# A change to a kernel

A Trainium2 kernel in raw Bass for eight cores. Each change is traced through the code before it is run; then its result is given, and at the end why.

## The inputs

From the reference program:

~~~python
kernel_name = 'mk_conv_seq_d1_conv_nchw256_4ce75c'
_drawn_inputs = setup_inputs
def setup_inputs(seed: int = 0):
    np.random.seed(seed)
    _w = jnp.asarray
    def _rec_inputs():
        import jax
        import jax.numpy as jnp
        _gk = jax.random.key(seed)
        x = -0.0002928 + 1 * jax.random.normal(jax.random.fold_in(_gk, 1), (4, 256, 64, 64), jnp.float32)
        return x
    x = _rec_inputs()
    def _L0_conv_setup():
        import jax, jax.numpy as jnp
        import numpy as np
        EPS = 1e-05
        key = jax.random.key(seed)
        ks = jax.random.split(key, 6)
        B, C, H, W = (4, 256, 64, 64)
        Cr = C // 4
        return {'x': jax.random.normal(ks[0], (B, C, H, W), dtype=jnp.float32), 'gamma': jax.random.normal(ks[1], (1,), dtype=jnp.float32), 'w1': jax.random.normal(ks[2], (Cr, C), dtype=jnp.float32) * 0.05, 'b1': jax.random.normal(ks[3], (Cr,), dtype=jnp.float32) * 0.05, 'w2': jax.random.normal(ks[4], (C, Cr), dtype=jnp.float32) * 0.05, 'b2': jax.random.normal(ks[5], (C,), dtype=jnp.float32) * 0.05}
    _L0_conv_all = _L0_conv_setup()
    _L0_conv_in = {k: v for k, v in _L0_conv_all.items() if k in ('gamma', 'w1', 'b1', 'w2', 'b2', )}
    del _L0_conv_all
    return {
        "x": x,
        "L0_conv_gamma": _L0_conv_in["gamma"],
        "L0_conv_w1": _L0_conv_in["w1"],
        "L0_conv_b1": _L0_conv_in["b1"],
        "L0_conv_w2": _L0_conv_in["w2"],
        "L0_conv_b2": _L0_conv_in["b2"],
    }
def setup_inputs(seed=0):
    import zlib
    import numpy as np
    out = dict(_drawn_inputs(seed))
    spreads = {}
    factors = {'L0_conv_w1': 3.122}
    for name, (base, spread) in spreads.items():
        noise = np.random.default_rng([zlib.crc32(name.encode()), seed]).standard_normal(out[name].shape)
        drawn = base * np.exp(spread * noise) if base else spread * noise
        out[name] = jnp.asarray(drawn.astype(out[name].dtype))
    for name, factor in factors.items():
        out[name] = (out[name] * factor).astype(out[name].dtype)
    return out
~~~

## The kernel

This version passes the check below. Parts that the changes do not touch are left out, as marked.

~~~python
import math
from collections import namedtuple
from contextlib import ExitStack
import numpy as np
import concourse.bass as bass
from concourse import mybir
F32 = mybir.dt.float32
F16 = mybir.dt.float16
I32 = mybir.dt.int32
ALU = mybir.AluOpType
ACT = mybir.ActivationFunctionType
AX = mybir.AxisListType
CORES = 8
P = 128
BLK = 512
TPB = BLK // P
RING = 4
# ... lines 18 to 21 left out
EPS = 1e-5
# ... lines 23 to 27 left out
Tile = namedtuple("Tile", "k kind row blk t v acc first last o kept taken pair bank before")
GROUP = 2
PAIR_TILES = 2
def block_order(NB):
    QB = NB // 2
    columns = [b for i in range(QB) for b in (i, QB + i)]
    return [columns[1], columns[0]] + columns[2:]
def tile_order(NB, NT, CH, slots):
    QB, QT = NB // 2, NT // 2
    tiles, accs = [], []
# ... lines 38 to 42 left out
    def add(kind, row, blk, t, pv=False, first=False, last=False, kept=(), taken=(), pair=None):
        nonlocal v, o
        other = kind == "other"
        k = len(tiles)
        bank = k % RING if own0 is None else (k - own0) % (RING - 1)
        tiles.append(Tile(k, kind, row, blk, t, v if pv else None, len(accs) if pv else None, first, last,
                          o if other else None, kept, taken, pair, bank, holds.get(bank)))
        holds[bank] = tiles[-1]
# ... lines 51 to 53 left out
    for g in range((NT - QT) // GROUP):
        for blk in columns if g else block_order(NB):
            inside = [c for c in range((blk - QB) * TPB, (blk - QB + 1) * TPB) if c >= 0]
            for t in range(GROUP):
                taken = tuple((c, unit[c, g]) for c in inside if c < g * GROUP)
                later = sorted({c // PAIR_TILES for c in inside if c >= (g + 1) * GROUP})
                kept = list(zip(later, sorted(free.pop() for _ in later)))
                unit.update({(g * GROUP + t, pair): slot for pair, slot in kept})
                add("other", QT + g * GROUP + t, blk, t, blk < QB, t == 0, t == GROUP - 1, kept=tuple(kept), taken=taken)
            if blk < QB:
                accs.append(blk)
            for c in inside:
                if c < g * GROUP:
# ... lines 67 to 72 left out
    for p in range(len(pairs) + 1):
        if p < len(pairs):
            i, j = pairs[p]
            for t in range(TPB):
                add("direct", i * TPB + t, j, t, True, t == 0, t == TPB - 1, pair=p)
            accs.append(j)
        if p >= 1:
            i, j = pairs[p - 1]
            for t in range(TPB):
                add("flip", j * TPB + t, i, t, True, t == 0, t == TPB - 1, pair=p - 1)
            accs.append(i)
    own0 = len(tiles)
    for i in range(QB):
        for t in range(TPB):
            add("direct", i * TPB + t, i, t, True, t == 0, t == TPB - 1)
        accs.append(i)
    return tiles, accs
def attention_gate_kernel(nc, xt, xq, gamma, w1t, b1, w2t, b2, out):
    NB, _, _, C = xt.shape
    N = NB * BLK
    NT = N // P
    QB, QT = NB // 2, NT // 2
    NQ = N // 2
    R = w1t.shape[1]
    CH = C // P
    assert CH == 2 and NB == 8 and GROUP == 2
    KEEP_SLOTS = 32
    KEEP_COLS = PAIR_TILES * P
    tiles, accs = tile_order(NB, NT, CH, KEEP_SLOTS)
    prepared = block_order(NB)
    place = {b: idx for idx, b in enumerate(prepared)}
    TILES = len(tiles)
    by_v = [tile for tile in tiles if tile.v is not None]
    others = [tile for tile in tiles if tile.o is not None]
    ends = {tile.k: tile for tile in by_v if tile.last}
    keeping = {tile.k: n for n, tile in enumerate(tile for tile in tiles if tile.kept)}
    OTHERS = len(others)
    PER_GROUP = GROUP * NB
# ... lines 111 to 115 left out
    BY_ACT = 3
# ... lines 117 to 120 left out
    for tile in by_v:
        if tile.v >= len(by_v) - Z_LATE:
            continue
        z_copy[tile.v] = tile.t % Z_COPIES
        z_prior[tile.v] = newest.get((tile.blk, z_copy[tile.v]))
        newest[tile.blk, z_copy[tile.v]] = tile.v
    def column(row):
        return place[row // TPB] * TPB + row % TPB
    with ExitStack() as ctx:
        def sb(name, shape, dt):
            return ctx.enter_context(nc.sbuf_tensor(name, shape, dt))
        def sem(name):
            return ctx.enter_context(nc.semaphore(name))
        xh = sb("xh", [P, NT, CH, P], F16)
        xl = sb("xl", [P, NT, CH, P], F16)
        xTh = sb("xTh", [P, NT, C], F16)
        xTl = sb("xTl", [P, NT, C], F16)
        store = sb("store", [P, EXP_SLOTS, BLK], F32)
        x_in = store[:, 0:NB * TPB * C // BLK, :].rearrange("p s n -> p (s n)").rearrange("p (i t c) -> p i t c", i=NB, t=TPB)
# ... lines 140 to 144 left out
        s_wide = weight[:, 0:QB * BLK // 2].bitcast(F16).rearrange("p (i t j) -> p i t j", i=QB, t=TPB)
        found = cacc[:].rearrange("p k n -> p (k n)").bitcast(F16).rearrange("p (t k j) -> p t k j", t=NT, k=CH)
        zsum = sb("zsum", [P, Z_COPIES, NQ], F32)
        shift = sb("shift", [P, NQ], F16)
        TURN_SLOTS = 3
        keep = sb("keep", [P, KEEP_SLOTS, KEEP_COLS], F32)
        xTn = keep[:, 0:TURN_SLOTS * TPB * C // KEEP_COLS, :].rearrange("p s n -> p (s n)").rearrange(
            "p (u t c) -> p u t c", u=TURN_SLOTS, t=TPB)
# ... lines 153 to 160 left out
        identh = sb("identh", [P, P], F16)
# ... lines 162 to 165 left out
        stats = sb("stats", [P, NT, 6], F32)
        mv = sb("mv", [P, NT, 2], F32)
        ve = sb("ve", [P, NT], F32)
        half = sb("half", [P, NT], F32)
        r0 = sb("r0", [P, NT], F32)
        r1 = sb("r1", [P, NT], F32)
        r2 = sb("r2", [P, NT], F32)
        r3 = sb("r3", [P, NT], F32)
        rs = sb("rs", [P, NT], F32)
        offset = sb("offset", [P, BY_ACT * TPB], F32)
        negm = sb("negm", [P, TPB], F32)
        d1 = sb("d1", [P, NT], F32)
        scol = sb("scol", [P, NT], F32)
        nbias = sb("nbias", [P, NT], F32)
        vmin = sb("vmin", [P, 1], F32)
        low = sb("low", [1, 1], F32)
        flag = sb("flag", [1, 1], I32)
        smax = sb("smax", [P, NB], F32)
        srow = sb("srow", [P, NT], F32)
        z_part = sb("z_part", [P, 2, GROUP, NB], F32)
        z_row = sb("z_row", [P, 2, GROUP], F32)
        rz_row = sb("rz_row", [P, 2, GROUP], F32)
# ... lines 188 to 190 left out
        w_pair = sb("w_pair", [P, NT, 2], F16)
# ... lines 192 to 209 left out
        ps = ctx.enter_context(nc.psum_tensor("ps", [P, 8, BLK], F32))
        ACC = RING
        SIDE = RING - 1
        SUM_BANK, MIN_BANK = 7, 6
        W_COL, H_COL, Z_COL = TPB, TPB + NT, TPB + NT + 1
        def side_bank(i):
            return SIDE if i < QB - 1 else 1
        def acc_bank(n):
            return ACC + CH * (n % 2)
        passed = sem("passed")
        x_ld = [sem(f"x_ld{i}") for i in range(NB)]
        par_in = sem("par_in")
        consts = sem("consts")
        par_done = sem("par_done")
        st_done = sem("st_done")
# ... lines 225 to 244 stand in the diff
        turned_ps = sem("turned_ps")
        wide_ps = sem("wide_ps")
        shift_across = [sem(f"shift_across{i}") for i in range(1, QB)]
        shift_done = sem("shift_done")
# ... lines 249 to 252 left out
        mx_s = sem("mx_s")
        mx_done = sem("mx_done")
        mx_chain = sem("mx_chain")
# ... lines 256 to 260 left out
        mx_free = sem("mx_free")
# ... lines 262 to 294 left out
        ez_done = sem("ez_done")
        y_ld = [sem(f"y_ld{j}") for j in range(QB)]
        y_done = sem("y_done")
# ... lines 298 to 305 stand in the diff
            i = tile.o // GROUP + BY_ACT
# ... lines 307 to 314 stand in the diff
            return z_added[v % E_SLOTS], 16 * (v // E_SLOTS + 1)
        def wait_apart(eng, *waits):
            for s, value in waits:
                eng.wait_ge(s, value)
            eng.sem_inc(passed, 1)
        z_wide = e_ring[:, by_v[-1].v % E_SLOTS, :]
        def copies_by(tile):
            if tile.pair is not None:
                return len(keeping) + tile.pair * TPB + tile.t + 1
            return len(keeping) + PAIRS * TPB + tile.blk * (TPB - 1) + min(tile.t + 1, TPB - 1)
        def cols(blk):
            return slice(blk * BLK, (blk + 1) * BLK)
        def channels(x, k, row, n):
            return x[:, row:row + n, k, :]
        def wide(frm):
            return frm.rearrange("p (t j) -> p t j", j=P)
        @block.sync
        def _(sp):
            for i, b in enumerate(prepared):
                sp.dma_start(x_in[:, i], xt[b]).then_inc(x_ld[i], 16)
            sp.dma_start(w1T[:], w1t.rearrange("(k p) r -> p k r", p=P)).then_inc(par_in, 16)
            sp.dma_start(w2T[:], w2t).then_inc(par_in, 16)
            sp.dma_start(b1c[:], b1.rearrange("(r a) -> r a", a=1)).then_inc(par_in, 16)
# ... lines 338 to 348 stand in the diff
                                           s_wide[:, i - 1].rearrange("p t j -> p (t j)")).then_inc(shift_across[i - 2], 16)
                wait_apart(sp, (xTl_done, i + 1))
                sp.dma_start_transpose(xl[:, n:n + TPB].rearrange("p t k j -> p (t k) j"),
                                       xTl[:, n:n + TPB, :].rearrange("p t c -> p (t c)")).then_inc(xl_across[i - 2], 16)
            wait_apart(sp, (w_done, OTHERS))
            for j in range(QB):
                sp.dma_start(y[:, j], xq[j]).then_inc(y_ld[j], 16)
            for j in range(QB):
                for k in range(CH):
                    wait_apart(sp, (y_done, j * CH + k + 1))
                    sp.dma_start(out[j][:, k], y[:, j, k]).then_inc(y_out, 16)
            sp.wait_ge(y_out, 16 * CH * QB)
        @block.gpsimd
        def _(pool):
# ... lines 363 to 365 left out
            nc.gpsimd.memset(ones16[:], 1.0).then_inc(consts, 1)
            nc.gpsimd.memset(zones[:], float(2.0 ** -Z_DOWN)).then_inc(consts, 1)
            nc.gpsimd.memset(zones16[:], float(2.0 ** -Z_DOWN)).then_inc(consts, 1)
# ... lines 369 to 400 stand in the diff
                wait_apart(pool, (e_done, v + 1), prior)
# ... lines 402 to 430 stand in the diff
                                                scale=rs[:, n:n + 1])
                last.then_inc(norm_act, 1)
# ... lines 433 to 445 stand in the diff
                act.wait_ge(xs_ps, 1)
# ... lines 447 to 466 stand in the diff
                pair, slot = tile.kept[0]
                n = len(tile.kept)
                a = (pair * PAIR_TILES % TPB) * P
# ... lines 470 to 472 left out
                nc.scalar.copy(to, frm).then_inc(copy_done, 1)
            def row_exps(tile):
# ... lines 475 to 480 left out
                elif tile.o < PER_GROUP:
                    act.wait_ge(*normalised(tile.o // 2))
                if g >= 2 and tile.o % PER_GROUP == 0:
                    act.wait_ge(zrow_done, g - 1)
                n = column(tile.row)
                nc.scalar.activation(store[:, tile.o % EXP_SLOTS, :], ps[:, tile.bank, :], ACT.Exp,
                                     bias=nbias[:, n:n + 1], scale=float(2.0 ** (-2 * XS)),
                                     accum_out=z_part[:, g % 2, tile.t, tile.blk:tile.blk + 1]).then_inc(row_exp, 1)
            def keep_scores(tile):
                act.wait_ge(s_ready, tile.k + 1)
                act.wait_ge(sub_done, tile.v + 1)
                if tile.pair is not None:
                    nc.scalar.copy(s_mem[:, tile.pair % 2, tile.t, :], ps[:, tile.bank, :]).then_inc(copy_done, 1)
                elif tile.t < TPB - 1:
                    later = slice((tile.t + 1) * P, BLK)
                    nc.scalar.copy(s_mem[:, tile.blk % 2, tile.t, later], ps[:, tile.bank, later]).then_inc(copy_done, 1)
# ... lines 497 to 503 left out
                    act.wait_ge(*added(v - E_SLOTS))
                nc.scalar.activation(e_ring[:, v % E_SLOTS, :], t_ring[:, v % EXPONENTS, :], ACT.Exp).then_inc(e_done, 1)
            def high_weight(j):
# ... lines 507 to 515 stand in the diff
                    exps(tile.v)
                if tile.kind == "other":
                    row_exps(tile)
# ... lines 519 to 525 stand in the diff
                if 0 <= tile.k - (OWN0 - 2 * NB) < NB:
                    high_weight(tile.k - (OWN0 - 2 * NB))
                if tile.k == OWN0 + 2:
                    act.wait_ge(wcol_ps, 1)
                    nc.scalar.copy(w_pair[:, :, 0], ps[:, SIDE, W_COL:W_COL + NT]).then_inc(wh_done, 1)
            act.wait_ge(zb_done, QB)
            act.wait_ge(el_done, by_v[-1].v + 1)
            nc.scalar.copy(z_wide, ps[:, side_bank(QB - 1), :]).then_inc(zw_done, 1)
# ... lines 534 to 541 left out
        def _(dve):
            count = [0]
            def chained(ins):
# ... lines 545 to 551 left out
                last.then_inc(st_done, 1)
            def variances(i):
                dve.wait_ge(st_done, i + 1)
# ... lines 555 to 564 stand in the diff
                dve.wait_ge(ve_done, n + 1)
                chained(nc.vector.tensor_tensor(r1[:, s], r0[:, s], r0[:, s], ALU.mult))
                chained(nc.vector.tensor_tensor(r2[:, s], r1[:, s], ve[:, s], ALU.mult))
                chained(nc.vector.tensor_scalar(r3[:, s], r2[:, s], -0.5 * 2 ** XS, 1.5 * 2 ** XS, ALU.mult, ALU.add))
                chained(nc.vector.tensor_tensor(rs[:, s], r3[:, s], r0[:, s], ALU.mult))
            def tokens(to, i):
                for t in range(TPB):
                    n = i * TPB + t
                    last = nc.vector.tensor_scalar(to[:, t, :], x_in[:, i, t, :], mv[:, n, 0:1], rs[:, n:n + 1],
# ... lines 574 to 602 stand in the diff
            chained(nc.vector.reciprocal(d1[:], ve[:]))
            nc.vector.tensor_scalar(nbias[:], d1[:], C * EPS, ES * math.log(2.0) - C, ALU.mult, ALU.add)
            nc.vector.tensor_scalar(scol[:], d1[:], -C * EPS, C - ES * math.log(2.0), ALU.mult, ALU.add)
            dve.wait_ge(vminT, 1)
            nc.vector.tensor_reduce(low[:], ps[0:1, MIN_BANK, 0:P], AX.X, ALU.min).then_inc(fchain, 1)
            dve.wait_ge(fchain, 1)
            nc.vector.tensor_scalar(flag[:], low[:], VAR_SAFE, None, ALU.is_lt).then_inc(flag_done, 1)
            wait_apart(dve, (flag_done, 1))
            search = dve.alloc_register("search_dve")
# ... lines 612 to 624 stand in the diff
                        dve.wait_ge(mx_turn, i)
                        dve.wait_ge(mx_xh, i)
                    tokens(searched, i).then_inc(mx_norm, 1)
# ... lines 628 to 653 stand in the diff
                nc.vector.tensor_copy(s_wide[:, i], scol[:, n:n + TPB].unsqueeze(2).broadcast_to([P, TPB, P])
                                      ).then_inc(wide_done, 1)
            def sub(tile):
                dve.wait_ge(s_ready, tile.k + 1)
                if tile.o is not None and tile.o < PER_GROUP and tile.t == 0:
                    dve.wait_ge(*((shift_across[tile.blk - 1], 16) if tile.blk else (shift_done, 1)))
                if tile.v >= EXPONENTS:
                    dve.wait_ge(e_done, tile.v - EXPONENTS + 1)
                nc.vector.scalar_tensor_tensor(t_ring[:, tile.v % EXPONENTS, :], ps[:, tile.bank, :], float(2.0 ** (-2 * XS)),
                                               shift[:, cols(tile.blk)], ALU.mult, ALU.subtract).then_inc(sub_done, 1)
            def low_part(v):
# ... lines 665 to 667 left out
                nc.vector.tensor_tensor(el_ring[:, v % RING, :], e_ring[:, v % E_SLOTS, :], eh_ring[:, v % RING, :],
                                        ALU.subtract).then_inc(el_done, 1)
            def add_context(tile):
                n, bank = tile.acc, acc_bank(tile.acc)
                dve.wait_ge(pv_done, tile.v + 1)
                to = cacc[:, :, cols(tile.blk)]
                if n < QB:
                    nc.vector.tensor_copy(to, ps[:, bank:bank + CH, :]).then_inc(acc_done, 1)
                else:
                    dve.wait_ge(acc_done, n)
                    nc.vector.tensor_tensor(to, to, ps[:, bank:bank + CH, :], ALU.add).then_inc(acc_done, 1)
            def row_sums(g):
                dve.wait_ge(row_exp, (g + 1) * PER_GROUP)
                nc.vector.tensor_reduce(z_row[:, g % 2, :], z_part[:, g % 2], AX.X, ALU.add).then_inc(zrow_done, 1)
# ... lines 682 to 684 left out
            def add_weight(tile):
                g = tile.o // PER_GROUP
                to = weight[:, cols(tile.blk)]
# ... lines 688 to 690 left out
                if g == 0 and tile.t == 0:
                    nc.vector.tensor_scalar(to, frm, rz_row[:, 0, 0:1], None, ALU.mult).then_inc(w_done, 1)
                else:
                    nc.vector.scalar_tensor_tensor(to, frm, rz_row[:, g % 2, tile.t:tile.t + 1], to, ALU.mult, ALU.add
                                                   ).then_inc(w_done, 1)
            def whole_sums(i):
                for s in range(Z_COPIES):
                    dve.wait_ge(*added(newest[i, s]))
                nc.vector.tensor_tensor(zsum[:, 0, cols(i)], zsum[:, 0, cols(i)], zsum[:, 1, cols(i)], ALU.add
                                        ).then_inc(zt_done, 1)
            def own_sums(i):
# ... lines 702 to 704 left out
                nc.vector.tensor_scalar(rz_pair[:, 0, :], rz[:], float(2.0 ** (ZS - Z_DOWN)), None, ALU.mult).then_inc(rchain, 1)
                dve.wait_ge(rchain, 3 * i + 2)
                nc.vector.scalar_tensor_tensor(rz_pair[:, 1, :], rz[:], float(2.0 ** (ZS - Z_DOWN)), rz_pair[:, 0, :],
                                               ALU.mult, ALU.subtract).then_inc(rchain, 1)
# ... lines 709 to 714 left out
            def normalise_context(i):
# ... lines 716 to 723 left out
                for k in range(CH):
                    to = cacc[:, k, cols(i)]
                    nc.vector.scalar_tensor_tensor(to, to, float(2.0 ** -(XS + ZS)), by, ALU.mult, ALU.mult,
                                                   accum_out=csum[:, k, i:i + 1]).then_inc(cn_done, 1)
            def last_context():
                dve.wait_ge(pv_done, by_v[-1].v + 1)
                for k in range(CH):
                    nc.vector.scalar_tensor_tensor(t_ring[:, k, :], ps[:, acc_bank(len(accs) - 1) + k, :], float(2.0 ** -(XS + ZS)),
                                                   z_wide, ALU.mult, ALU.mult,
                                                   accum_out=csum[:, k, QB:QB + 1]).then_inc(cn_done, 1)
            def low_weight(j):
# ... lines 735 to 743 stand in the diff
                if tile is not None and tile.v is not None:
                    sub(tile)
                after = k - LAG - OWN0
# ... lines 747 to 750 left out
                if waiting is not None:
                    low_part(waiting)
                waiting = tile.v if tile is not None else None
# ... lines 754 to 763 stand in the diff
                w = k - PAIR0 + OTHERS if tile is None or tile.o is None else tile.o
                if 0 <= w - W_LAG < OTHERS:
                    add_weight(others[w - W_LAG])
                if w % PER_GROUP == 0 and 1 <= w // PER_GROUP <= GROUPS:
                    row_sums(w // PER_GROUP - 1)
                if 0 <= k - 1 - (OWN0 - 2 * NB) < NB:
                    low_weight(k - 1 - (OWN0 - 2 * NB))
                if k == OWN0 + 3:
                    dve.wait_ge(wh_done, 1)
                    nc.vector.tensor_tensor(w_pair[:, :, 1], ps[:, SIDE, W_COL:W_COL + NT], w_pair[:, :, 0], ALU.subtract
                                            ).then_inc(wp_done, 1)
                if k == OWN0 + TPB + CH:
                    dve.wait_ge(o_ps, 1)
                    nc.vector.tensor_reduce(osum[:], ps[:, SIDE, 0:2 * CH].rearrange("p (k a) -> p k a", k=CH),
                                            AX.X, ALU.add).then_inc(gchain, 1)
# ... lines 779 to 781 left out
                    nc.vector.scalar_tensor_tensor(base[:], osum[:], float(2.0 ** -XS), xsum[:], ALU.mult, ALU.add
# ... lines 783 to 791 left out
            nc.vector.tensor_reduce(ctot[:], csum[:, :, 0:QB], AX.X, ALU.add).then_inc(gchain, 1)
            dve.wait_ge(gchain, 3)
            nc.vector.tensor_tensor(pool_in[:], ctot[:], base[:], ALU.add).then_inc(pin_done, 1)
            last_context()
            dve.wait_ge(cn_done, (QB + 1) * CH)
            to = cacc[:, :, cols(QB - 1)]
            nc.vector.tensor_tensor(to, to, t_ring[:], ALU.add).then_inc(cn_last, 1)
            dve.wait_ge(ez_done, CH)
            nc.vector.tensor_scalar(ez1[:], ez[:], 1.0, None, ALU.add).then_inc(gchain, 1)
# ... lines 801 to 804 left out
            nc.vector.tensor_scalar(gcw[:], cw[:], gam[:], None, ALU.mult).then_inc(gchain, 1)
            dve.wait_ge(gchain, 6)
            for j in range(QB):
# ... lines 808 to 810 left out
                for k in range(CH):
                    nc.vector.scalar_tensor_tensor(y[:, j, k, :], cacc[:, k, cols(j)], gcw[:, k:k + 1], y[:, j, k, :],
                                                   ALU.mult, ALU.add).then_inc(y_done, 1)
        @block.tensor
        def _(pe):
            def sums_x(i):
                pe.wait_ge(x_ld[i], 16)
                for t in range(0, TPB, CH):
                    last = nc.tensor.matmul(ps[0:1, SUM_BANK, :], ones[:], x_in[:, i, t:t + CH, :].rearrange("p t c -> p (t c)"),
                                            start=(i == 0 and t == 0), stop=(i == NB - 1 and t == TPB - CH))
# ... lines 821 to 829 stand in the diff
                before = tile.before
                if before is None:
                    return
                if before.kind == "other":
                    pe.wait_ge(row_exp, before.o + 1)
                if before.kept:
                    pe.wait_ge(copy_done, keeping[before.k] + 1)
                if before.kind == "direct":
# ... lines 838 to 866 stand in the diff
                    kept = [keep[:, unit, :] for _, unit in tile.taken]
                    copies = sum(1 for at in keeping if at < tile.k - tile.o % PER_GROUP)
                else:
                    kept = [s_mem[:, tile.blk % 2, u, :] for u in range(tile.t if tile.pair is None else 0)]
                    copies = copies_by(tile) - (tile.t < TPB - 1)
                new = len(kept) * P
                if new < BLK:
                    for k in range(CH):
                        for a, c in ((xh, xh), (xh, xl), (xl, xh)):
                            last = nc.tensor.matmul(wide(ps[:, slot, new:]), a[:, tile.row, k, :],
                                                    channels(c, k, tile.blk * TPB + len(kept), TPB - len(kept)),
                                                    start=(k == 0 and a is xh and c is xh), stop=(k == CH - 1 and a is xl))
                if kept:
                    pe.wait_ge(copy_done, copies)
                for i, scored in enumerate(kept):
                    last = nc.tensor.transpose(ps[:, slot, i * P:(i + 1) * P], scored[:, tile.t * P:(tile.t + 1) * P], identf[:])
                last.then_inc(s_ready, 1)
# ... lines 884 to 890 left out
            def context(tile):
                bank = acc_bank(tile.acc)
                pe.wait_ge(el_done, tile.v + 1)
# ... lines 894 to 905 stand in the diff
                                                start=(tile.first and a is xTh and c is eh_ring),
                                                stop=(tile.last and c is el_ring))
                last.then_inc(pv_done, 1)
# ... lines 909 to 928 left out
            def spread_sums(i):
                pe.wait_ge(rz_done, i + 1)
                for t in range(TPB):
                    for a in range(2):
                        last = nc.tensor.matmul(ps[:, side_bank(i), t * P:(t + 1) * P], rz_wide[:, a, t, :], identh[:],
                                                start=(a == 0), stop=(a == 1))
                last.then_inc(zb_done, 1)
            def weight_columns():
                pe.wait_ge(wl_cast, NB)
                pe.wait_ge(sub_done, tiles[OWN0 - 1].v + 1)
                for t in range(NT):
# ... lines 940 to 943 left out
            def other_sums(k, part):
                pe.wait_ge(wp_done, 1)
                o = 2 * k
                for t in range(part * QT, (part + 1) * QT):
                    nc.tensor.matmul(ps[:, SIDE, o:o + 2], xTh[:, t, k * P:(k + 1) * P], w_pair[:, t, :],
                                     start=(t == 0), stop=False)
                    nc.tensor.matmul(ps[:, SIDE, o:o + 1], xTl[:, t, k * P:(k + 1) * P], w_pair[:, t, 0:1],
                                     start=False, stop=(t == NT - 1))
            def token_sums():
                for k in range(CH):
                    for t in range(CH):
                        last = nc.tensor.matmul(ps[:, SIDE, 2 * CH + k:2 * CH + k + 1], x_row[0:1, t, k * P:(k + 1) * P],
                                                ones[0:1, :], start=(t == 0), stop=(t == CH - 1))
# ... lines 957 to 980 stand in the diff
                    for k in range(CH):
                        for t in range(TPB):
                            last = nc.tensor.transpose(ps[:, ACC + k, t * P:(t + 1) * P], searched[:, t, k * P:(k + 1) * P],
                                                       identf[:])
                    last.then_inc(mx_turn, 1)
                with pe.Fori(0, NT) as r:
                    for u in range(QB):
                        pe.wait_ge(mx_free, 1)
                        pe.sem_inc(mx_free, -1)
                        for j in range(2):
                            for k in range(CH):
# ... lines 992 to 1001 stand in the diff
                    if tiles[k].kind == "flip":
                        flipped(tiles[k])
                    else:
                        scores(tiles[k])
# ... lines 1006 to 1010 left out
                done = tiles[k - LAG] if k >= LAG else None
# ... lines 1012 to 1039 left out
def kernel(x, L0_conv_gamma, L0_conv_w1, L0_conv_b1, L0_conv_w2, L0_conv_b2):
# ... lines 1041 to 1043 left out
    B, C, H, W = x.shape
    N = H * W
    NB, QB, CH = N // BLK, N // BLK // 2, C // P
# ... lines 1047 to 1054 left out
    for core in range(CORES):
        b, h = divmod(core, CORES // B)
        tokens = np.roll(x[b].reshape(C, N), -h * (N // 2), axis=1)
        xt = np.ascontiguousarray(tokens.reshape(C, NB, TPB, P).transpose(1, 3, 2, 0))
# ... lines 1059 to 1069 left out
~~~

## The check

Each version is built for the chip and then run in the instruction-level simulator with its race detector on. The run must end, and the outputs must be finite and agree with the reference within bounds. A version can fail by a data race, a semaphore race, a deadlock, NaN or inf, wrong values, a read of memory that it has not written, or a refusal by the build. The simulator fills memory that was never written with NaN and refuses most reads of bytes that still belong to an earlier tile.

## Change 1, to the kernel above

~~~diff
--- before.py
+++ after.py
@@ -225,20 +225,17 @@
         ag_done = sem("ag_done")
         ve_done = sem("ve_done")
         pow_done = sem("pow_done")
-        rs_done = sem("rs_done")
         rs_pool = sem("rs_pool")
         pchain = sem("pchain")
         norm_act = sem("norm_act")
         norm_done = sem("norm_done")
-        xTh_act = sem("xTh_act")
-        xTh_pool = sem("xTh_pool")
+        xTh_done = sem("xTh_done")
         xTl_done = sem("xTl_done")
         xs_ps = sem("xs_ps")
         xsum_done = sem("xsum_done")
         xrow_done = sem("xrow_done")
-        xh_done = sem("xh_done")
         xl_done = sem("xl_done")
-        xh_across = [sem(f"xh_across{i}") for i in range(2, NB)]
+        xh_across = [sem(f"xh_across{i}") for i in range(NB)]
         xl_across = [sem(f"xl_across{i}") for i in range(2, NB)]
         dchain = sem("dchain")
         wide_done = sem("wide_done")
@@ -298,8 +295,8 @@
         cn_last = sem("cn_last")
         y_out = sem("y_out")
         block = ctx.enter_context(nc.Block())
-        CHUNKS = [0, 1, 2, 4, 6, 8]
-        ACT_CASTS = BY_ACT + 1
+        CHUNKS = [0, 1, 2, 3, 5, 8]
+        POOL_ROOTS = 3
         def prepares(tile):
             if tile.o is None or tile.o >= PER_GROUP or tile.t != GROUP - 1:
                 return 0
@@ -307,8 +304,6 @@
             return i if BY_ACT < i < NB else 0
         def normalised(i):
             return (norm_act, i + 1) if i < BY_ACT else (norm_done, i - BY_ACT + 1)
-        def cast(i):
-            return (xTh_act, i + 1) if i < ACT_CASTS else (xTh_pool, i - ACT_CASTS + 1)
         def chunk(n):
             return slice(CHUNKS[n] * TPB, CHUNKS[n + 1] * TPB)
         def added(v):
@@ -338,11 +333,13 @@
             with nc.allow_non_contiguous_dma(reason="a few hundred bytes"):
                 sp.dma_start(b2c[:], b2.rearrange("(k p) -> p k", p=P)).then_inc(par_in, 16)
             sp.dma_start(gam[:], gamma.rearrange("(a g) -> a g", a=1).broadcast_to([P, 1])).then_inc(par_in, 16)
-            for i in range(2, NB):
+            for i in range(NB):
                 n = prepared[i] * TPB
-                wait_apart(sp, cast(i))
+                wait_apart(sp, (xTh_done, i + 1))
                 sp.dma_start_transpose(xh[:, n:n + TPB].rearrange("p t k j -> p (t k) j"),
-                                       xTh[:, n:n + TPB, :].rearrange("p t c -> p (t c)")).then_inc(xh_across[i - 2], 16)
+                                       xTh[:, n:n + TPB, :].rearrange("p t c -> p (t c)")).then_inc(xh_across[i], 16)
+                if i < 2:
+                    continue
                 if i - 1 < QB:
                     wait_apart(sp, (wide_done, i))
                     sp.dma_start_transpose(shift[:, cols(i - 1)].rearrange("p (t j) -> p t j", t=TPB),
@@ -369,32 +366,35 @@
             pool.wait_ge(consts, 6)
             nc.gpsimd.affine_select(out=identf[:], in_=identf[:], compare_op=ALU.not_equal, fill=1.0, base=0,
                                     pattern=[[-1, P]], channel_multiplier=1).then_inc(consts, 1)
+            def guarded(n):
+                pool.wait_ge(ag_done, CHUNKS[n + 1])
+                s = chunk(n)
+                nc.gpsimd.tensor_scalar(ve[:, s], mv[:, s, 1], EPS, None, ALU.add).then_inc(ve_done, 1)
             def power(n):
                 pool.wait_ge(ve_done, n + 1)
                 s = chunk(n)
                 nc.gpsimd.tensor_tensor(r0[:, s], ve[:, s], half[:, s], ALU.pow).then_inc(pow_done, 1)
             def roots(n):
-                s, one = chunk(n), slice(CHUNKS[n] * TPB, (CHUNKS[n] + 1) * TPB)
+                s, first = chunk(n), 5 * n
+                if n:
+                    pool.wait_ge(rs_pool, n)
                 pool.wait_ge(pow_done, n + 1)
                 nc.gpsimd.tensor_tensor(r1[:, s], r0[:, s], r0[:, s], ALU.mult).then_inc(pchain, 1)
-                nc.gpsimd.tensor_scalar(negm[:], mv[:, one, 0], -1.0, None, ALU.mult).then_inc(pchain, 1)
-                pool.wait_ge(pchain, 1)
+                nc.gpsimd.tensor_scalar(negm[:], mv[:, s, 0], -1.0, None, ALU.mult).then_inc(pchain, 1)
+                pool.wait_ge(pchain, first + 1)
                 nc.gpsimd.tensor_tensor(r2[:, s], r1[:, s], ve[:, s], ALU.mult).then_inc(pchain, 1)
-                pool.wait_ge(pchain, 3)
+                pool.wait_ge(pchain, first + 3)
                 nc.gpsimd.tensor_scalar(r3[:, s], r2[:, s], -0.5 * 2 ** XS, 1.5 * 2 ** XS, ALU.mult, ALU.add).then_inc(pchain, 1)
-                pool.wait_ge(pchain, 4)
+                pool.wait_ge(pchain, first + 4)
                 nc.gpsimd.tensor_tensor(rs[:, s], r3[:, s], r0[:, s], ALU.mult).then_inc(pchain, 1)
-                pool.wait_ge(pchain, 5)
-                nc.gpsimd.tensor_tensor(offset[:, one], negm[:], rs[:, one], ALU.mult).then_inc(rs_pool, 1)
-            def high_transposed(i):
-                wait_apart(pool, normalised(i))
-                n = prepared[i] * TPB
-                nc.gpsimd.tensor_copy(xTh[:, n:n + TPB, :], xTn[:, i % TURN_SLOTS]).then_inc(xTh_pool, 1)
-            def low_transposed(i):
-                wait_apart(pool, cast(i))
-                n = prepared[i] * TPB
-                nc.gpsimd.tensor_tensor(xTl[:, n:n + TPB, :], xTn[:, i % TURN_SLOTS], xTh[:, n:n + TPB, :], ALU.subtract
-                                        ).then_inc(xTl_done, 1)
+                pool.wait_ge(pchain, first + 5)
+                nc.gpsimd.tensor_tensor(offset[:, s], negm[:], rs[:, s], ALU.mult).then_inc(rs_pool, 1)
+            def low_transposed(i, tiles=range(TPB)):
+                wait_apart(pool, (xTh_done, i + 1))
+                for t in tiles:
+                    n = prepared[i] * TPB + t
+                    nc.gpsimd.tensor_tensor(xTl[:, n, :], xTn[:, i % TURN_SLOTS, t, :], xTh[:, n, :], ALU.subtract
+                                            ).then_inc(xTl_done, 1)
             def add_sums(tile):
                 v = tile.v
                 prior = (z_zero, 1) if z_prior[v] is None else added(z_prior[v])
@@ -402,29 +402,29 @@
                 nc.gpsimd.dma_start(zsum[:, z_copy[v], cols(tile.blk)], e_ring[:, v % E_SLOTS, :], accum_op=ALU.add
                                     ).then_inc(z_added[v % E_SLOTS], 16)
             nc.gpsimd.memset(zsum[:], 0.0).then_inc(z_zero, 1)
-            power(0)
-            power(1)
+            for n in range(POOL_ROOTS):
+                guarded(n)
+                power(n)
+                roots(n)
             low_transposed(0)
-            power(2)
-            roots(2)
-            low_transposed(1)
+            guarded(3)
             power(3)
+            low_transposed(1, range(0, 2))
+            guarded(4)
+            low_transposed(1, range(2, TPB))
             low_transposed(2)
             power(4)
-            low_transposed(3)
             for tile in tiles:
                 if tile.v in z_copy:
                     add_sums(tile)
                 if prepares(tile):
-                    if prepares(tile) >= ACT_CASTS:
-                        high_transposed(prepares(tile))
                     low_transposed(prepares(tile))
         @block.scalar
         def _(act):
             act.wait_ge(consts, 7)
             nc.scalar.copy(identh[:], identf[:]).then_inc(par_done, 1)
             def normalise(i):
-                act.wait_ge(*((rs_done, i + 1) if i < 2 else (rs_pool, 1)))
+                act.wait_ge(rs_pool, i + 1)
                 for t in range(TPB):
                     n = i * TPB + t
                     last = nc.scalar.activation(xTn[:, i, t, :], x_in[:, i, t, :], ACT.Identity, bias=offset[:, n:n + 1],
@@ -433,13 +433,9 @@
             def high_transposed(i):
                 act.wait_ge(*normalised(i))
                 n = prepared[i] * TPB
-                nc.scalar.copy(xTh[:, n:n + TPB, :], xTn[:, i % TURN_SLOTS]).then_inc(xTh_act, 1)
-            def high(i):
-                act.wait_ge(turned_ps, 2 * i + 1)
-                for k in range(CH):
-                    nc.scalar.copy(channels(xh, k, prepared[i] * TPB, TPB), wide(ps[:, ACC + k, :])).then_inc(xh_done, 1)
+                nc.scalar.copy(xTh[:, n:n + TPB, :], xTn[:, i % TURN_SLOTS]).then_inc(xTh_done, 1)
             def low(i):
-                act.wait_ge(turned_ps, 2 * i + 2)
+                act.wait_ge(turned_ps, i + 1)
                 for k in range(CH):
                     nc.scalar.copy(channels(xl, k, prepared[i] * TPB, TPB), wide(ps[:, ACC + k, :])).then_inc(xl_done, 1)
             def row_of_x():
@@ -447,20 +443,20 @@
                 nc.scalar.copy(x_row[:], ps[0:1, SUM_BANK, :].rearrange("p (t c) -> p t c", t=CH)).then_inc(xrow_done, 1)
             normalise(0)
             high_transposed(0)
-            high(0)
             normalise(1)
             high_transposed(1)
+            normalise(2)
             low(0)
-            high(1)
-            normalise(2)
             high_transposed(2)
-            low(1)
             act.wait_ge(par_in, 16 * 5)
             nc.scalar.mul(nb2[:], b2c[:], -1.0).then_inc(par_done, 1)
+            low(1)
+            act.wait_ge(wide_ps, 1)
+            nc.scalar.copy(shift[:, cols(0)], ps[:, MIN_BANK, :]).then_inc(shift_done, 1)
             act.wait_ge(shifts_final, 1)
             def keep_rows(tile):
                 if tile.o == PER_GROUP:
-                    act.wait_ge(xTl_done, NB)
+                    act.wait_ge(xTl_done, TPB * NB)
                 if not tile.kept:
                     return
                 act.wait_ge(s_ready, tile.k + 1)
@@ -507,9 +503,6 @@
                 act.wait_ge(w_done, OTHERS)
                 nc.scalar.copy(wh[:, cols(j)], weight[:, cols(j)]).then_inc(wh_cast, 1)
             for tile in tiles:
-                if tile.k == 1:
-                    act.wait_ge(wide_ps, 1)
-                    nc.scalar.copy(shift[:, cols(0)], ps[:, ACC, :]).then_inc(shift_done, 1)
                 if tile.kind == "direct":
                     keep_scores(tile)
                 if tile.v is not None:
@@ -519,7 +512,7 @@
                     keep_rows(tile)
                     if tile.o == 1:
                         high_transposed(BY_ACT)
-                    if BY_ACT < prepares(tile) < ACT_CASTS:
+                    if prepares(tile):
                         high_transposed(prepares(tile))
                     if tile.o == PER_GROUP // 2 - 1:
                         row_of_x()
@@ -555,10 +548,6 @@
                 for t in range(i * TPB, (i + 1) * TPB):
                     last = nc.vector.bn_aggr(mv[:, t, :], stats[:, t, :])
                 last.then_inc(ag_done, 1)
-            def guarded(n):
-                dve.wait_ge(ag_done, CHUNKS[n + 1])
-                s = chunk(n)
-                nc.vector.tensor_scalar(ve[:, s], mv[:, s, 1], EPS, None, ALU.add).then_inc(ve_done, 1)
             def inverse_roots(n, chained):
                 s = chunk(n)
                 dve.wait_ge(pow_done, n + 1)
@@ -574,29 +563,12 @@
                                                    ALU.subtract, ALU.mult)
                 return last
             def normalise(i):
-                dve.wait_ge(xTl_done, i - TURN_SLOTS + 1)
+                dve.wait_ge(xTl_done, TPB * (i - TURN_SLOTS + 1))
                 tokens(xTn[:, i % TURN_SLOTS], i).then_inc(norm_done, 1)
             dve.wait_ge(consts, 7)
-            def scales(n):
-                inverse_roots(n, chained)
-                s = chunk(n)
-                nc.vector.scalar_tensor_tensor(offset[:, s], mv[:, s, 0], -1.0, rs[:, s], ALU.mult, ALU.mult
-                                               ).then_inc(rs_done, 1)
             for i in range(NB):
                 statistics(i)
-                if i < 2:
-                    variances(i)
-                    guarded(i)
-                    if i == 0:
-                        scales(0)
-                    continue
-                if i == 2:
-                    scales(1)
-                    continue
-                if i % 2:
-                    variances(i - 1)
-                    variances(i)
-                    guarded((i + 1) // 2)
+                variances(i)
             dve.wait_ge(ag_done, NB)
             nc.vector.tensor_reduce(vmin[:], mv[:, :, 1], AX.X, ALU.min).then_inc(vmin_done, 1)
             dve.wait_ge(ve_done, len(CHUNKS) - 1)
@@ -612,13 +584,13 @@
             dve.reg_load(search, flag[0:1, 0:1])
             with dve.If_ne(search, 0):
                 dve.wait_ge(dchain, count[0])
-                dve.wait_ge(rs_pool, 1)
+                dve.wait_ge(rs_pool, POOL_ROOTS)
                 again = [0]
                 def chained_here(ins):
                     again[0] += 1
                     ins.then_inc(mx_roots, 1)
                     dve.wait_ge(mx_roots, again[0])
-                for n in range(3, len(CHUNKS) - 1):
+                for n in range(POOL_ROOTS, len(CHUNKS) - 1):
                     inverse_roots(n, chained_here)
                 for i in range(NB):
                     if i:
@@ -628,26 +600,27 @@
                     dve.wait_ge(mx_norm, i + 1)
                     dve.sem_inc(mx_tokens, 1)
                     dve.wait_ge(mx_turn, i + 1)
-                    n = prepared[i] * TPB
-                    nc.vector.tensor_copy(found[:, n:n + TPB], ps[:, ACC:ACC + CH, :].rearrange("p k (t j) -> p t k j", j=P)
+                    nc.vector.tensor_copy(found[:, i * TPB:(i + 1) * TPB], ps[:, ACC:ACC + CH, :].rearrange("p k (t j) -> p t k j", j=P)
                                           ).then_inc(mx_xh, 1)
                 dve.wait_ge(mx_xh, NB)
                 dve.sem_inc(mx_free, 1)
-                for r in range(NT):
-                    n = column(r)
+                with dve.Fori(0, NT) as r:
                     for u in range(QB):
-                        dve.wait_ge(mx_s, QB * r + u + 1)
+                        dve.wait_ge(mx_s, 1)
+                        dve.sem_inc(mx_s, -1)
                         nc.vector.tensor_reduce(smax[:, u * 2:(u + 1) * 2], ps[:, ACC:ACC + 2, :], AX.X, ALU.max
                                                 ).then_inc(mx_done, 1)
-                        dve.wait_ge(mx_done, QB * r + u + 1)
+                        dve.wait_ge(mx_done, 1)
+                        dve.sem_inc(mx_done, -1)
                         dve.sem_inc(mx_free, 1)
-                    nc.vector.tensor_reduce(srow[:, n:n + 1], smax[:], AX.X, ALU.max).then_inc(mx_chain, 1)
-                    dve.wait_ge(mx_chain, r + 1)
+                    nc.vector.tensor_reduce(srow[:, bass.ds(r, 1)], smax[:], AX.X, ALU.max).then_inc(mx_chain, 1)
+                    dve.wait_ge(mx_chain, 1)
+                    dve.sem_inc(mx_chain, -1)
                 nc.vector.tensor_scalar(nbias[:], srow[:], -2.0 ** (-2 * XS), ES * math.log(2.0), ALU.mult, ALU.add
                                         ).then_inc(mx_chain, 1)
                 nc.vector.tensor_scalar(scol[:], srow[:], 2.0 ** (-2 * XS), -ES * math.log(2.0), ALU.mult, ALU.add
                                         ).then_inc(mx_chain, 1)
-                dve.wait_ge(mx_chain, NT + 2)
+                dve.wait_ge(mx_chain, 2)
             dve.sem_inc(shifts_final, 1)
             def widen(i):
                 n = place[i] * TPB
@@ -735,9 +708,9 @@
                 dve.wait_ge(wh_cast, j + 1)
                 nc.vector.tensor_tensor(wl[:, cols(j)], weight[:, cols(j)], wh[:, cols(j)], ALU.subtract).then_inc(wl_cast, 1)
             widen(0)
-            dve.wait_ge(rs_pool, 1)
+            widen(1)
+            inverse_roots(POOL_ROOTS, chained)
             normalise(BY_ACT)
-            widen(1)
             waiting = None
             for k in range(TILES + LAG + 2):
                 tile = tiles[k] if k < TILES else None
@@ -754,10 +727,9 @@
                 if k - LAG - 1 in ends and ends[k - LAG - 1] is not by_v[-1]:
                     add_context(ends[k - LAG - 1])
                 if k == GROUP:
-                    inverse_roots(3, chained)
                     widen(2)
                 if k == 2 * GROUP:
-                    inverse_roots(4, chained)
+                    inverse_roots(POOL_ROOTS + 1, chained)
                     widen(3)
                 if tile is not None and prepares(tile):
                     normalise(prepares(tile))
@@ -821,9 +793,8 @@
                 return last
             def turned_shifts():
                 pe.wait_ge(wide_done, 1)
-                pe.wait_ge(xl_done, CH * 2)
                 for t in range(TPB):
-                    last = nc.tensor.matmul(ps[:, ACC, t * P:(t + 1) * P], s_wide[:, 0, t, :], identh[:],
+                    last = nc.tensor.matmul(ps[:, MIN_BANK, t * P:(t + 1) * P], s_wide[:, 0, t, :], identh[:],
                                             start=True, stop=True)
                 last.then_inc(wide_ps, 1)
             def free_bank(tile):
@@ -838,29 +809,22 @@
                     pe.wait_ge(copy_done, copies_by(before))
                 if before.v is not None:
                     pe.wait_ge(sub_done, before.v + 1)
-            def turned(x, i):
+            def turned_low(i):
+                pe.wait_ge(xTl_done, TPB * (i + 1))
+                if i:
+                    pe.wait_ge(xl_done, CH * i)
                 for k in range(CH):
                     for t in range(TPB):
-                        last = nc.tensor.matmul(ps[:, ACC + k, t * P:(t + 1) * P], x[:, prepared[i] * TPB + t, k * P:(k + 1) * P],
+                        last = nc.tensor.matmul(ps[:, ACC + k, t * P:(t + 1) * P], xTl[:, prepared[i] * TPB + t, k * P:(k + 1) * P],
                                                 identh[:], start=True, stop=True)
                 last.then_inc(turned_ps, 1)
-            def turned_high(i):
-                pe.wait_ge(*cast(i))
-                if i:
-                    pe.wait_ge(xl_done, CH * i)
-                turned(xTh, i)
-            def turned_low(i):
-                pe.wait_ge(xTl_done, i + 1)
-                pe.wait_ge(xh_done, CH * (i + 1))
-                turned(xTl, i)
             def scores(tile):
                 free_bank(tile)
                 if tile.o is not None and tile.o < PER_GROUP and tile.t == 0:
+                    pe.wait_ge(xh_across[place[tile.blk]], 16)
                     if place[tile.blk] < 2:
-                        pe.wait_ge(xh_done, CH * (place[tile.blk] + 1))
                         pe.wait_ge(xl_done, CH * (place[tile.blk] + 1))
                     else:
-                        pe.wait_ge(xh_across[place[tile.blk] - 2], 16)
                         pe.wait_ge(xl_across[place[tile.blk] - 2], 16)
                 slot = tile.bank
                 if tile.kind == "other":
@@ -894,12 +858,12 @@
                 if tile.first and tile.acc >= 2:
                     pe.wait_ge(acc_done, tile.acc - 1)
                 if tile.v == 0:
-                    pe.wait_ge(xTl_done, 1)
+                    pe.wait_ge(xTl_done, TPB)
                     pe.wait_ge(shift_done, 1)
                 if tile.first and tile.acc == 1:
                     pe.wait_ge(xrow_done, 1)
                 if tile.o == 2 * PER_GROUP:
-                    pe.wait_ge(xTl_done, NB)
+                    pe.wait_ge(xTl_done, TPB * NB)
                 for k in range(CH):
                     for a, c in ((xTh, eh_ring), (xTl, eh_ring), (xTh, el_ring)):
                         last = nc.tensor.matmul(ps[:, bank + k, :], a[:, tile.row, k * P:(k + 1) * P], c[:, tile.v % RING, :],
@@ -957,24 +921,18 @@
                 last.then_inc(o_ps, 1)
             pe.wait_ge(consts, 7)
             pe.wait_ge(par_done, 1)
-            for i in range(3):
+            for i in range(NB - 2):
                 sums_x(i)
-            turned_high(0)
-            sums_x(3)
             turned_low(0)
-            sums_x(4)
-            turned_high(1)
-            scores(tiles[0])
-            scores(tiles[1])
-            sums_x(5)
+            sums_x(NB - 2)
             pe.wait_ge(vmin_done, 1)
             nc.tensor.matmul(ps[0:1, MIN_BANK, 0:P], vmin[:], identf[:], start=True, stop=True).then_inc(vminT, 1)
-            turned_low(1)
+            scores(tiles[0])
             wait_apart(pe, (flag_done, 1))
             search = pe.alloc_register("search_pe")
             pe.reg_load(search, flag[0:1, 0:1])
             with pe.If_ne(search, 0):
-                pe.wait_ge(xl_done, CH * 2)
+                pe.wait_ge(xl_done, CH)
                 with pe.Fori(0, NB):
                     pe.wait_ge(mx_tokens, 1)
                     pe.sem_inc(mx_tokens, -1)
@@ -992,10 +950,11 @@
                                 last = nc.tensor.matmul(wide(ps[:, ACC + j, :]), found[:, bass.ds(r, 1), k, :],
                                                         channels(found, k, (u * 2 + j) * TPB, TPB), start=(k == 0), stop=(k == CH - 1))
                         last.then_inc(mx_s, 1)
+                pe.wait_ge(mx_free, 1)
+            turned_low(1)
+            scores(tiles[1])
             turned_shifts()
             for k in range(GROUP, TILES + LAG):
-                if k == 3 * GROUP:
-                    sums_x(NB - 2)
                 if k == 3 * GROUP + 1:
                     sums_x(NB - 1).then_inc(xs_ps, 1)
                 if k < TILES:
~~~

### Trace

1. Hunks in the diff's order.
   - Semaphores: `rs_done`, `xTh_act`, `xTh_pool` and `xh_done` go. `xTh_done` comes, and `xh_across` grows to NB.
   - Constants: `CHUNKS = [0, 1, 2, 3, 5, 8]`, `POOL_ROOTS = 3`. `ACT_CASTS` and `cast` go.
   - SP: the `xh` transposes run for all eight blocks, with a `continue` for i < 2.
   - Pool: `guarded` moves here and `roots` runs for chunks 0 to 2. `low_transposed` works per 128-token tile and increments `xTl_done` once per tile. The calls are reordered.
   - ACT: all `high_transposed` calls, no `high`, and the `shift` copy now from `MIN_BANK`.
   - ACT, DVE and PE waits on `xTl_done` are scaled by TPB where shown.
   - DVE: `scales` and `guarded` go, the search loop becomes `Fori`, and `widen(1)` moves earlier.
   - PE: `turned_high` goes, `turned_shifts` uses bank 6, and the prologue is reordered.

2. Do the new Pool roots fit their buffers? `negm` is [P, 4], and chunks 0, 1 and 2 span 4 columns each. `offset` is [P, 12], and chunk 2 ends at column 12. `negm` is rewritten only after `pool.wait_ge(rs_pool, n)`, which covers the previous `offset` instruction. `pchain` gains 5 per trip (r1, negm, r2, r3, rs), so `first = 5 * n` gives waits of 1, 3, 4, 5, then 6, 8, 9, 10, then 11, 13, 14, 15. The counts agree. All operands are SBUF, so Pool's lack of a PSUM port does not matter.

3. Does every root exist before use? ACT's `normalise(i)` waits `rs_pool` at i+1 for i = 0, 1, 2. DVE calls `inverse_roots(3)` for blocks 3 and 4 before `normalise(3)`, and `inverse_roots(4)` at k = 4. `normalise(5)` comes at o = 5, so chunk 4 is ready. `power(3)` and `power(4)` are both issued on Pool. These close.

4. PSUM bank 6: `vminT` is written there and read by DVE into `low`. PE passes `wait_apart(pe, (flag_done, 1))` before `turned_shifts`, and `flag` depends on `low`. ACT reads bank 6 after `wide_ps`. The first context waits `pe.wait_ge(shift_done, 1)` before any accumulator, so accumulator 1 (banks 6 and 7) follows the copy. That is ordered.

5. Banks 4 and 5: `turned_low(1)` waits `xl_done` at 2, after both of ACT's `low(0)` copies. If the search runs, DVE's last `mx_free` increment is left at 1 and PE waits for it before `turned_low(1)`. DVE adds 1 + NT*QB and PE subtracts NT*QB, so this balances.

6. First scores: `block_order(8)` is [4, 0, 1, 5, 2, 6, 3, 7]. Tile 0 has block 4, place 0, and waits `xh_across[0]` at 16 and `xl_done` at 2. SP issues that transpose after `xTh_done` 1. Block 0 waits `xh_across[1]` and `xl_done` 4. All `xh` bytes have a writer. All transposes come from SP, which is one stream by the Trainium skill's DMA page, so no second transposing stream appears.

7. Now the unit of `xTl_done`. One block used to add 1 and now adds 4. Users in the diff: DVE `TPB * (i - TURN_SLOTS + 1)`, ACT `TPB * NB`, PE `TPB * (i + 1)`, `TPB` and `TPB * NB`. Is any user left in the old unit? SP's loop, outside every hunk, still has `wait_apart(sp, (xTl_done, i + 1))` in front of the `xl` transpose.

8. Run SP by hand. At i = 2 it waits `xTh_done` 3, issues `xh` for block 1, waits `wide_done` 2, issues the shift transpose, then waits `xTl_done` 3. Three is met by three of the four tiles of prepared block 0. The DMA then reads `xTl[:, 4:8, :]`, which Pool writes in `low_transposed(2)` as increments 9 to 12.

9. Could another wait order that read? `xTh_done` 3 comes from ACT and precedes `low_transposed(2)` rather than following it. `wide_done` 2 comes from DVE, which waited `ve_done` 5. Pool's `guarded(4)` gives that count, and it stands before the second half of `low_transposed(1)` and before `low_transposed(2)`. The vmin and flag path passes through PE's `turned_low(0)` and `scores(tiles[0])`, which need only block 0's `xTl`. So Pool's write and SP's DMA read have no order. The write may land in time at i = 2, since DVE's chain before `widen(1)` is long, but nothing guarantees it.

10. Later trips: at i = 7 SP waits `xTh_done` 8, then `xTl_done` 8, already met by blocks 0 and 1. Pool's `low_transposed(7)` starts on the very same `xTh_done` 8. The DMA read and the write overlap freely there.

11. Is every block's low part still produced? Pool calls `low_transposed` for 0, 1 (in two halves) and 2, then for `prepares(tile)`. With `i = tile.o // GROUP + BY_ACT` and `return i if BY_ACT < i < NB else 0`, o = 1 gives 3, which is rejected; o = 3, 5, 7, 9 give 4, 5, 6, 7. The old explicit `low_transposed(3)` was removed. Block `prepared[3]` = 5, tiles 20 to 23 of `xTl`, is never written.

12. Consequences of step 11: `xTl_done` ends at 7 × 4 = 28. ACT's `act.wait_ge(xTl_done, TPB * NB)` at o = 16 asks for 32, and so does PE at `tile.o == 2 * PER_GROUP`. Both would wait for ever. Before that, SP at i = 3 waits `xTl_done` 4, which is met, and transposes the unwritten tiles 20 to 23 into `xl`. That is a read of memory that the kernel has not written.

13. DVE's waits under the shortfall: `normalise(6)` needs 16, met by blocks 0, 1, 2 and 4; `normalise(7)` needs 20, met with block 5. So DVE's token blocks are all prepared, and the stall lies at count 32.

14. Weighing. Three consequences come from two slips: the unordered `xl` transpose reads (from i = 2), the read of never-written `xTl` (i = 3), and a permanent wait for 32 (o = 16). In SP's order the unordered read of block 1's `xTl` is met first. It is unordered on every schedule, even where the bytes happen to be there. The unwritten read is the next candidate and the hang comes after both. The forecast is a data race on `xTl` between Pool's writes and SP's transposing DMA.

Verdict before the run: it fails with a data race (chance of passing: 2 in 100).

### Result

The version failed with a data race.

~~~text
RaceCondition: Single-core race (core 0)
READ(xTl) without proper synchronization with prior op WRITE(xTl) which is Pool instruction #49, but this READ is only synchronized with Pool instructions through #46. The current op is SDMA packets on HWDGE queue of SP (qSPDynamicHW) engines 0,1,2,3,4,5,6,7,8,9,10,11,12,13,14,15 (#17 on engine 0).
Prior Instruction I-229 :  PL TensorTensor out=[dt.float16@xTl_set+1024:[[8192, 128], [1, 256]]] in=[dt.float32@keep_set+2048:[[8192, 128], [1, 256]], dt.float16@xTh_set+1024:[[8192, 128], [1, 256]]] op=AluOpType.subtract  update:S[xTl_done]++1
Current Instruction I-79 :  SP DmaTransposeAnt out=[dt.float16@xl_set+1024:[[8192, 128], [128, 8], [1, 128]]] in=[dt.float16@xTl_set+1024:[[8192, 128], [1, 1024]]] tile_src_rows=16 tile_src_cols=128  update:S[xl_across2]+=16
~~~

## Trying a fix

Steps 7 to 9 found it: the READ of `xTl_set+1024` is SP's i = 2 transpose (`xl_across2`), whose wait of 3 predates Pool's WRITE #49, the first of increments 9 to 12. SP must wait `TPB * (i + 1)`; step 11's lost `low_transposed(3)` must return.

~~~diff
--- before.py
+++ after.py
@@ -345,5 +345,5 @@
                     sp.dma_start_transpose(shift[:, cols(i - 1)].rearrange("p (t j) -> p t j", t=TPB),
                                            s_wide[:, i - 1].rearrange("p t j -> p (t j)")).then_inc(shift_across[i - 2], 16)
-                wait_apart(sp, (xTl_done, i + 1))
+                wait_apart(sp, (xTl_done, TPB * (i + 1)))
                 sp.dma_start_transpose(xl[:, n:n + TPB].rearrange("p t k j -> p (t k) j"),
                                        xTl[:, n:n + TPB, :].rearrange("p t c -> p (t c)")).then_inc(xl_across[i - 2], 16)
@@ -415,4 +415,5 @@
             low_transposed(2)
             power(4)
+            low_transposed(3)
             for tile in tiles:
                 if tile.v in z_copy:
~~~

SP now waits 12 at i = 2 and 32 at i = 7, each covering the block it reads. The restored call makes eight blocks of four increments, so the waits for 32 can end. It waits for `xTh_done` 4, which ACT gives at o = 1 without needing `add_sums`, so no cycle appears. The remaining risk is a fault hidden behind the first, in the new prologue or the search loop. Chance of passing: 84 in 100.

The patched version passed the check.

The run confirms that the two edits together pass; neither was tested alone, and the patched version was not run on a chip. The patch cures the fault: SP now waits for the Pool writes of the block it transposes. It gives up the unordered overlap of that read with those writes, and keeps the per-tile increments. The printed waits of ACT, DVE and PE are already in tiles, so none needs mending.

## Why change 1 failed

Where nothing else orders a read after the writes, a wait protects it only when its count cannot be reached before those writes are done. That rule comes from the code and the message; the Trainium skill's DMA page places ordering in a semaphore wait. Before the change, one increment per block made SP's count right. A second rule covers the dropped call: every block needs a producer, or its bytes and its share of the total are missing.

On a chip the transpose could take stale bytes. With the call missing, block 5 would never be written and the waits for 32 would hang; neither was run.

The trace in hindsight. The forecast was right, by the real cause. Steps 7 to 9 decided it, and they rest on no left-out line. Their conclusion holds, but one detail of step 9 is false: PE issues the `vminT` matmul before `scores(tiles[0])`, so unless the search runs, the flag path to `wide_done` passes through `turned_low(0)` but not through that call.

Steps 11 and 12 found the second fault, the dropped `low_transposed(3)`: 7 × 4 = 28 increments against a wait for 32, and tiles 20 to 23 unwritten. The patched version restores the call. The unwritten read and the hang were never seen, because the race stopped the first run.

To carry over. When a change makes a producer raise a semaphore several times per block instead of once, find every wait on that semaphore, including those outside the edited hunks, and recount both the thresholds and the final total from the calls that remain.
